# A change to a kernel

A Trainium2 kernel in raw Bass. Each change is traced through the code before it is run; then its result is given, and at the end why.

## The inputs

The reference program's inputs, by name, type and shape:

~~~text
x: float32 [4, 128, 128]
ctx_1024: float32 [4, 2048, 128]
mask_BxS2_if0: int32 [4, 2048]
mask_1x1xSxS2_ik0: int32 [1, 1, 128, 2048]
L0_xattn_Wk: float32 [128, 128]
L0_xattn_bk: float32 [128]
L0_xattn_Wv: float32 [128, 128]
L0_xattn_bv: float32 [128]
L0_xattn_Wq: float32 [128, 128]
L0_xattn_bq: float32 [128]
L0_xattn_Woff: float32 [80, 128]
L0_xattn_boff: float32 [80]
L0_xattn_Wo: float32 [128, 128]
L0_xattn_bo: float32 [128]
L0_attn_Wq: float32 [128, 128]
L0_attn_Wk: float32 [128, 128]
L0_attn_Wv: float32 [128, 128]
L0_attn_Wo: float32 [128, 128]
L0_attn_gn_weight: float32 [128]
L0_attn_gn_bias: float32 [128]
L0_ffn_Wg: float32 [8, 128]
L0_ffn_W1: float32 [8, 512, 128]
L0_ffn_b1: float32 [8, 512]
L0_ffn_Wo: float32 [128, 256]
L0_ffn_bo: float32 [128]
L1_xattn_Wq: float32 [128, 128]
L1_xattn_bq: float32 [128]
L1_xattn_Wk: float32 [128, 128]
L1_xattn_bk: float32 [128]
L1_xattn_Wv: float32 [128, 128]
L1_xattn_bv: float32 [128]
L1_xattn_Wo: float32 [128, 128]
L1_xattn_bo: float32 [128]
L1_attn_attention_mask: bool [2, 256]
L1_attn_ln1_w: float32 [128]
L1_attn_ln1_b: float32 [128]
L1_attn_ln2_w: float32 [128]
L1_attn_ln2_b: float32 [128]
L1_attn_conv_w: float32 [128, 2]
L1_attn_Wq: float32 [128, 64]
L1_attn_Wk: float32 [128, 64]
L1_attn_Wv: float32 [128, 128]
L1_attn_Wg: float32 [128, 128]
L1_attn_Wout: float32 [128, 128]
L1_attn_router_w: float32 [16, 8, 2]
L1_attn_w1: float32 [128, 352]
L1_attn_w3: float32 [128, 352]
L1_attn_w2: float32 [352, 128]
L1_ffn_router_w: float32 [8, 128]
L1_ffn_w1: float32 [8, 128, 512]
L1_ffn_w2: float32 [8, 512, 128]
~~~

## The kernel

This version passes the check below. Parts that the changes do not touch are left out, as marked.

~~~python
from contextlib import ExitStack
import concourse.bass as bass
import numpy as np
from concourse import mybir
F32 = mybir.dt.float32
BF16 = mybir.dt.bfloat16
I32 = mybir.dt.int32
ALU = mybir.AluOpType
ACT = mybir.ActivationFunctionType
AX = mybir.AxisListType
P = 128
B = 4
D = 128
S2 = 2048
H = 16
HD = D // H
NK = 5
E1 = H * NK
QL = 32
NE = 8
# ... lines 21 to 28 left out
TOK = B * P
UNITS = 8
STEPS = UNITS * NK
LEAD = 17
REACH = 31.4
WARM = 13
# ... lines 35 to 38 left out
def constants():
# ... lines 40 to 47 left out
    spot = np.ones((P, P), np.float32)
# ... lines 49 to 52 left out
    fit = np.stack([np.where(rr < 60, np.float32(S2) / np.float32(S2 - 1), 1.0), -1.0 * (term >= 1), -1.0 * (term >= 2)], 1)
# ... lines 54 to 57 left out
    mid = np.where(rr[:, None] < 60, 64 * hf[:, None] + jq // QL * QL + 14.96, odd)
# ... lines 59 to 86 left out
    c["c_rows"] = np.concatenate([t.reshape(-1), tri.reshape(-1)]).astype(np.float32)[None]
# ... lines 88 to 98 stand in the diff
COLS = {n: i for i, n in enumerate(
    ["bq", "gn_w", "gn_b", "x_bq", "x_bk", "eps", "ln1_w", "ln1_b", "conv0", "conv1", "ln2_w", "ln2_b"])}
B1COL = len(COLS)
NCOLS = B1COL + NE * 4
def layouts(i):
    f = lambda n: np.asarray(i[n])
    a = {}
# ... lines 106 to 111 stand in the diff
    wv = f("L0_xattn_Wv").T.reshape(D, H, 1, HD)
    wkv = np.concatenate([wk, wv], 2).reshape(D, 2 * D)
# ... lines 114 to 129 left out
    a["w_f1"] = f("L1_ffn_w1").transpose(1, 0, 2).reshape(D, NE * HID1)
# ... lines 131 to 137 stand in the diff
            f("L1_attn_ln2_w"), f("L1_attn_ln2_b")]
    a["cols"] = np.concatenate([np.stack(cols, 1), f("L0_ffn_b1").reshape(NE * 4, P).T], 1)
    a.update(constants())
    return {k: np.ascontiguousarray(v) for k, v in a.items()}
STAGES = "ABCDEF"
def program(nc, t, out):
    ctx = ExitStack()
    with ctx:
        def sb(name, shape, dt=F32):
            return ctx.enter_context(nc.sbuf_tensor(name, shape, dt))
        def sem(name):
            return ctx.enter_context(nc.semaphore(name))
# ... lines 150 to 156 left out
        pos = sb("pos_sb", [P, S2 // P])
        head16 = sb("head16_sb", [P, H])
# ... lines 159 to 165 stand in the diff
        RSTD = sb("RSTD", [P, B])
# ... lines 167 to 172 stand in the diff
        row = lambda n: rows[:, ROWS[n]]
        col = lambda n: cols[:, COLS[n]:COLS[n] + 1]
        w_a = sb("w_a_sb", [P, 3 * 256])
        wq, woff = w_a[:, 0:D], w_a[:, D:384].rearrange("p (g n) -> p g n", g=4)
        wkv, wo = w_a[:, 384:640], w_a[:, 640:768]
        w_b = sb("w_b_sb", [P, 6 * D])
        w_c = sb("w_c_sb", [P, 8 + 2 * D])
        w_d = sb("w_d_sb", [P, 4 * D])
# ... lines 181 to 193 left out
        SCR = sb("SCR", [P, 5120])
        before_b = room(SCR, 5120)
        KVW = sb("KVW", [P, 2 * B, H, 2, 2 * HD])
# ... lines 197 to 199 left out
        refc, fit, rest1, rest2 = place[:, 0:4], place[:, 4:5], place[:, 5:6], place[:, 6:7]
        loc, mid, pick = place[:, 7:71], place[:, 71:135], place[:, 135:155]
        QpT = before_b([P, TOK])
        Qq = before_b([P, 2, H, 2, HD])
# ... lines 204 to 212 stand in the diff
        SEL = SELH[:, 0:20 * P].rearrange("p (e m) -> p e m", e=20)
        spot = SELH[:, 20 * P:21 * P]
# ... lines 215 to 219 left out
        WIN = first([P, B, 160])
        TAIL = first([P, B, P])
        DEV = first([P, 4, 256])
# ... lines 223 to 249 left out
        after = room(KEEP, 5120)
        w_c1 = later([P, NE * 2 * HID0])
        after_c = room(w_c1, 4096)
        after_a = room(SCR, 5120)
# ... lines 254 to 258 left out
        SCOF = sb("SCO", [P, B * H * NK])[:, :]
        SCO = SCOF.rearrange("p (a g n k) -> p a g n k", a=2, g=4, n=8)
        GSCO = SCOF.rearrange("p (b h k) -> p b h k", b=B, h=H)
        VSF = keep([P, B * H * NK * HD])
        VS = VSF.rearrange("p (a g n d k) -> p a g n d k", a=2, g=4, n=8, d=HD)
# ... lines 264 to 266 left out
        CT = sb("CT", [P, B, D])
        CTA = CT[:, :, :].rearrange("p (a f) n -> p a f n", a=2)
        CTT = sb("CTT", [P, TOK])
# ... lines 270 to 277 left out
        qT = after([P, B, P])
# ... lines 279 to 289 left out
        PR = sb("PR", [P, B, NE])
# ... lines 291 to 306 left out
        MN = sb("MN", [P, B, H])
# ... lines 308 to 313 stand in the diff
        MIX = sb("MIX", [P, 4])
        QK = after_a([P, B, 2, 64])
# ... lines 316 to 318 left out
        GS = after_c([P, B, D])
        LGT = sb("LGT", [P, 2, B, H])
# ... lines 321 to 327 stand in the diff
        OQ = after_c([P, B, D])
        HF = room(decay[:, :, :].rearrange("p h t -> p (h t)"), 2048)([P, 3, TOK])
        BK = ctx.enter_context(nc.psum_tensor("BK", [P, 8, 512], F32))
        bank = lambda i: BK[:, i, :]
        loads = {n: sem("in_" + n) for n in (
            "x", "ident", "rows", "crows", "cols", "w_q", "w_a", "win", "tail", "pos", "sel", "w_b", "w_c",
            "w_c1", "w_d", "w_e", "w_f1", "w_f2", "decay", "flags")}
        dve_chain = sem("dve_chain")
        act_chain = sem("act_chain")
        pool_chain = sem("pool_chain")
        ln_var, ln_rstd, ln_xhat = sem("ln_var"), sem("ln_rstd"), sem("ln_xhat")
        ln_xT_ps, ln_xT = sem("ln_xT_ps"), sem("ln_xT")
# ... lines 340 to 346 stand in the diff
        a_z, a_exp, a_dev, a_sco, a_soft, a_mix, a_ctx = (sem("a_" + n) for n in ("z", "exp", "dev", "sco", "soft", "mix", "ctx"))
        ctx_ready, ctxT_ps, ctxT_ready, proj_ps = (sem(n) for n in ("ctx_ready", "ctxT_ps", "ctxT_ready", "proj_ps"))
        xb_ready, x_ready = sem("xb_ready"), sem("x_ready")
        b_qk_ps, b_v_ps, b_rot, b_v = (sem("b_" + n) for n in ("qk_ps", "v_ps", "rot", "v"))
# ... lines 351 to 355 left out
        d_mb, d_q_ps, d_q, d_blk, d_s_ps, d_mx, d_mn, d_exp = (
            sem("d_" + n) for n in ("mb", "q_ps", "q", "blk", "s_ps", "mx", "mn", "exp"))
        d_pT_ps, d_pT, d_pT2, d_o_ps, d_om = (sem("d_" + n) for n in ("pT_ps", "pT", "pT2", "o_ps", "om"))
# ... lines 359 to 362 left out
        flag_rows, flag_sum, flag_a, flag_d = (sem("flag_" + n) for n in ("rows", "sum", "a", "d"))
# ... lines 364 to 366 left out
        ga_ge, ga_d_ps, ga_abs, ga_w, ga_samp, ga_add, ga_exp, ga_ctx = (
            sem("ga_" + n) for n in ("ge", "d_ps", "abs", "w", "samp", "add", "exp", "ctx"))
        ga_zero = sem("ga_zero")
        gd_in, gd_mask, gd_m0, gd_kv_ps, gd_k, gd_v = (sem("gd_" + n) for n in ("in", "mask", "m0", "kv_ps", "k", "v"))
        gd_q, gd_s_ps, gd_chain, gd_neg, gd_exp, gd_tr, gd_p, gd_o_ps, gd_o, gd_oT_ps, gd_oT = (
# ... lines 372 to 380 stand in the diff
            done = len([q for q in before if (q in "CF") == (before[-1] in "CF")])
            if before[-1] in "CF":
                eng.wait_ge(e_sum, 2 * NE * done - 1 + half)
            else:
                eng.wait_ge(x_ready, 2 * done - 1 + half)
# ... lines 386 to 396 left out
        def vcopy(act, v):
            act.wait_ge(a_prod, v + 1)
            act.activation(VS[:, v // 4, v % 4].rearrange("p n d k -> p n d k"),
# ... lines 400 to 406 stand in the diff
        hbank = lambda u: bank(HBANKS[u % 6])
# ... lines 408 to 410 left out
        def _(sp):
# ... lines 412 to 424 stand in the diff
            load(head16[:, :], t["c_head16"], "flags")
            load(mtail[:, :], t["mask_q"][:, S2 - P:S2], "flags")
# ... lines 427 to 458 left out
        def _(pool):
            chain = [0]
            def settle(ins):
# ... lines 462 to 469 stand in the diff
            def power(n):
                for h in range(2):
# ... lines 472 to 507 stand in the diff
                    power(LN_C if s == "C" else LN_F)
                if s == "D":
                    pool.wait_ge(b_o_ps, 4)
                    pool.wait_ge(kd_ready, 1)
                    for b in range(B):
                        pool.tensor_tensor(QB[:, 0, 4 * b:4 * b + 4, :], kTd[:, b, :].unsqueeze(1).to_broadcast([P, 4, P]),
                                           head[:, :].unsqueeze(2).to_broadcast([P, 4, P]), ALU.mult).then_inc(d_blk, 1)
# ... lines 515 to 517 left out
                    pool.memset(own(ONEH[:, :, :]), 1.0).then_inc(d_blk, 1)
# ... lines 519 to 530 stand in the diff
                    q2 = Q2[:, :, :, :].rearrange("p b a n -> p (b a n)")
# ... lines 532 to 541 left out
        def _(act):
            chain = [0]
            def settle(ins):
                chain[0] += 1
                ins.then_inc(act_chain, 1)
                act.wait_ge(act_chain, chain[0])
# ... lines 548 to 584 stand in the diff
                        if v >= 4:
                            act.wait_ge(a_tr_ps, v - 3)
                        act.activation(SK[:, v % 4, :, 64 * i:64 * i + 64].rearrange("p k (j q) -> p j k q", j=2),
                                       bank(sample_bank(n))[:, 0:2 * NK * QL].rearrange("p (j k q) -> p j k q", j=2, k=NK),
                                       ACT.Copy).then_inc(a_sk, 1)
                    def exponentials(w):
# ... lines 591 to 597 stand in the diff
                        if v >= 2 and k == 0:
# ... lines 599 to 606 stand in the diff
# ... lines 607 to 614 left out
                    with act.If(flagged(act, flag_a, FAI)):
                        with act.Fori(0, B * (S2 // P) * E1) as n:
                            act.wait_ge(ga_d_ps, n + 2)
# ... lines 618 to 624 stand in the diff
                    act.activation(wv_mid[:, :], BK[:, 4, 0:D], ACT.Copy).then_inc(b_v, 1)
                    tail()
                    norm_T(LN_B, 7)
                    act.wait_ge(b_v_ps, 2)
                    act.activation(own(VZ), bank(4).rearrange("p (i j d) -> p i j d", i=16, j=4), ACT.Copy).then_inc(b_v, 1)
# ... lines 630 to 678 left out
                    def turned(b):
                        for g in (0, 2):
                            n = 4 * b + g
                            act.wait_ge(d_pT_ps, n + 1)
                            if b >= 2 and g == 0:
                                act.wait_ge(d_o_ps, b - 1)
                            act.activation(PT[:, b % 2, 4 * g:4 * g + 4, :], bank(4), ACT.Copy).then_inc(d_pT, 1)
# ... lines 686 to 731 left out
        def _(dve):
            chain = [0]
            def settle(ins):
                chain[0] += 1
                ins.then_inc(dve_chain, 1)
                dve.wait_ge(dve_chain, chain[0])
# ... lines 738 to 774 left out
            def mixing_weights():
# ... lines 776 to 778 left out
# ... lines 779 to 795 stand in the diff
                shape[axis] = n
                return v.to_broadcast(shape)
            dve.memset(KVW[0:64, :, :, 1, :], 0.0)
            dve.wait_ge(loads["x"], 16)
# ... lines 800 to 805 left out
            def tail():
                dve.wait_ge(loads["flags"], 80)
# ... lines 808 to 811 left out
# ... lines 812 to 818 stand in the diff
                dve.wait_ge(flag_sum, 2)
                dve.tensor_copy(FDI[:, :], BK[0:1, 0, 0:1]).then_inc(flag_d, 1)
            for s in STAGES:
                if s == "A":
# ... lines 823 to 829 left out
                    def split(g):
                        settle(dve.tensor_scalar(YW, Y[:, g, :], 0.0, -1.0, ALU.is_lt, ALU.mult))
                        settle(dve.scalar_tensor_tensor(out=IX, in0=Y[:, g, :], scalar=fit, in1=YW, op0=ALU.mult, op1=ALU.add))
                        settle(dve.tensor_copy(HI, IX))
                        settle(dve.scalar_tensor_tensor(out=REM, in0=HI, scalar=rest1, in1=IX, op0=ALU.mult, op1=ALU.add))
                        settle(dve.tensor_copy(MD, REM))
                        dve.scalar_tensor_tensor(out=R[:, g, :], in0=MD, scalar=rest2, in1=REM, op0=ALU.mult, op1=ALU.add)\
                           .then_inc(a_r, 1)
                    settle(positions(0))
# ... lines 839 to 855 stand in the diff
                        dve.wait_ge(loads["flags"], 64)
                        settle(dve.tensor_reduce(FLA[:, 0:1], MKB[:, :, :], AX.XY, ALU.max, apply_absolute_value=True))
# ... lines 858 to 870 stand in the diff
                    def soften(w, step):
                        a, g = w // 2, 2 * (w % 2)
                        z = SCO[:, a, g:g + 2].rearrange("p g n k -> p (g n) k")
                        m1, m2 = (v[:, :, :].rearrange("p b h -> p (b h)")[:, 16 * w:16 * w + 16] for v in (SM1, SM2))
                        if step == 0:
                            dve.wait_ge(a_sco, 2 * w + 2)
                            dve.tensor_reduce(m1, z, AX.X, ALU.min).then_inc(a_soft, 1)
                        if step == 1:
                            dve.wait_ge(a_soft, 4 * w + 1)
                            dve.tensor_tensor(z, z, over(m1, NK, 2), ALU.subtract).then_inc(a_z, 1)
                        if step == 2:
                            dve.wait_ge(a_exp, w + 1)
                            dve.tensor_reduce(m1, z, AX.X, ALU.add).then_inc(a_soft, 1)
                        if step == 3:
                            dve.wait_ge(a_soft, 4 * w + 2)
                            dve.reciprocal(m2, m1).then_inc(a_soft, 1)
                        if step == 4:
# ... lines 888 to 899 stand in the diff
                                    ins = dve.tensor_reduce(CTA[:, a, f, 32 * i:32 * i + 32].rearrange("p (h d) -> p h d", h=4),
                                                            VS[:, a, i].rearrange("p (h f) d k -> p f h d k", f=2)[:, f],
                                                            AX.X, ALU.add)
# ... lines 903 to 920 stand in the diff
                            score(v - 2)
                        if v >= 3 and v % 2 and k in (1, 2):
                            soften((v - 3) // 2, k - 1)
                        if v >= 4 and v % 2 == 0 and k < 3:
# ... lines 925 to 936 stand in the diff
# ... lines 937 to 972 left out
                                dve.tensor_tensor(GKV, BK[:, 7, 0:2 * D], row("bkv"), ALU.add).then_inc(ga_kv, 1)
# ... lines 974 to 1017 left out
                        for a in range(2):
                            ins = dve.tensor_copy(GU[:, 256 * a:256 * a + 256].rearrange("p (f c n) -> p f c n", f=2, c=2),
                                                  bank(6)[:, 256 * a:256 * a + 256].rearrange("p (c f n) -> p f c n", f=2, c=2))
# ... lines 1021 to 1028 stand in the diff
                    norm(LN_B, X, XH)
                    dve.wait_ge(loads["decay"], 64)
# ... lines 1031 to 1058 left out
                if s in "CF":
# ... lines 1060 to 1071 left out
                    other, own = over(PR[:, :, :], NE, 2), over(PR[:, :, :], NE, 3)
# ... lines 1073 to 1079 stand in the diff
                    settle(dve.tensor_reduce(RK[:, :, :], CMP[:, :, :, :], AX.X, ALU.add))
# ... lines 1081 to 1091 left out
                            ins = dve.scalar_tensor_tensor(out=X[:, b, :], in0=row("ff_bo"), scalar=S1[:, b:b + 1],
                                                           in1=X[:, b, :], op0=ALU.mult, op1=ALU.add)
# ... lines 1094 to 1124 left out
                if s == "D":
# ... lines 1126 to 1140 left out
                    def turned(b, g):
                        dve.wait_ge(d_pT_ps, 4 * b + g + 1)
                        if b >= 2 and g == 1:
                            dve.wait_ge(d_o_ps, b - 1)
                        dve.tensor_copy(PT[:, b % 2, 4 * g:4 * g + 4, :], bank(5).rearrange("p (h t) -> p h t", h=4)).then_inc(d_pT2, 1)
# ... lines 1146 to 1167 left out
                    with dve.If(flagged(dve, flag_d, FDI)):
# ... lines 1169 to 1176 left out
                        with dve.Fori(0, B) as b:
# ... lines 1178 to 1199 left out
                                                  None, ALU.mult).then_inc(gd_o, 1)
# ... lines 1201 to 1208 stand in the diff
                    dve.wait_ge(ln_xT_ps, xT_count(LN_E))
# ... lines 1210 to 1289 left out
        def _(pe):
# ... lines 1291 to 1299 left out
            def stay_warm(bk, n=WARM):
                for _ in range(n):
                    pe.matmul(BK[:, bk, 0:P], ident[:, :], ident[:, :], start=True, stop=True)
            def project(w, banks=(7, 5)):
                for b in range(B):
# ... lines 1305 to 1312 stand in the diff
                                   ident[:, :])
            ins.then_inc(ln_xT_ps, 1)
            def tail():
                pe.wait_ge(loads["w_d"], 16)
# ... lines 1317 to 1322 left out
            for s in STAGES:
                if s == "A":
                    def half_of(v, a, f):
# ... lines 1326 to 1354 stand in the diff
                        a, g = v // 4, v % 4
# ... lines 1356 to 1362 stand in the diff
                        ins.then_inc(a_ix_ps, 1)
# ... lines 1364 to 1380 left out
                    def back(v):
                        pe.wait_ge(a_sk, 2 * v + 2)
                        if v:
                            pe.wait_ge(a_vs, v)
                            pe.wait_ge(a_prod, v)
                        else:
                            pe.wait_ge(a_qq, 1)
                            pe.wait_ge(kvw_ready, 4)
                        if v == 5:
                            pe.wait_ge(flag_rows, 1)
                            pe.matmul(BK[0:1, 6, 256:257], FLA[:, :], ones[:, 0:1], start=True, stop=True).then_inc(flag_sum, 1)
                        for k in range(NK):
                            ins = pe.transpose(BK[:, 5 + k // 4, k % 4 * P:k % 4 * P + P], SK[:, v % 4, k, :], ident[:, :])
                        ins.then_inc(a_tr_ps, 1)
                    pe.wait_ge(a_sel, 1)
# ... lines 1396 to 1417 stand in the diff
                        pe.wait_ge(ga_once, 1)
                        pe.matmul(BK[:, 0, 0:B], ones[:, :], GSM[:, 3, :], start=True, stop=True).then_inc(ga_once_ps, 1)
# ... lines 1420 to 1445 left out
                        for i in range(4):
# ... lines 1447 to 1455 stand in the diff
                    pe.wait_ge(proj_ps, 2)
# ... lines 1457 to 1551 left out
                if s == "D":
# ... lines 1553 to 1604 left out
                    with pe.If(flagged(pe, flag_d, FDI)):
# ... lines 1606 to 1608 left out
                        with pe.Fori(0, B) as b:
# ... lines 1610 to 1637 left out
# ... lines 1638 to 1645 stand in the diff
                    pe.wait_ge(ln_xT, xT_count(LN_E))
                    pe.wait_ge(loads["w_e"], 64)
                    pe.wait_ge(l_mix, 1)
                    for b in range(B):
                        ins = pe.matmul(BK[:, b, 0:WE_O], XT[:, b * P:(b + 1) * P], w_e[:, 0:WE_O], start=True, stop=True)
# ... lines 1651 to 1657 stand in the diff
                    pe.wait_ge(ln_xT, xT_count(LN_E2))
                    for j, (o, w) in enumerate(FFT):
                        for c in range(2):
                            bk = j if c == 0 else (3, 4, 6)[j]
# ... lines 1662 to 1682 left out
~~~

## The check

Each version is built for the chip and then run in the instruction-level simulator with its race detector on. The run must end, and the outputs must be finite and agree with the reference within bounds. A version can fail by a data race, a semaphore race, a deadlock, NaN or inf, wrong values, a read of memory that it has not written, or a refusal by the build. The simulator fills memory that was never written with NaN and refuses most reads of bytes that still belong to an earlier tile. The race detector takes semaphore waits and drains, with what follows from them, as order. Queue order serves between TensorE's matmuls and transposes, except in the row-tile case below; on another engine it does not order a compute instruction's write after an earlier compute instruction's read, whatever the distance. It also counts as data races, when nothing orders them, two engines on one PSUM bank and 32-partition quadrant, reads included; two matmuls from different row tiles of one tiling mode into one bank and quadrant; and two Pool instructions in which different Q7 cores both read or both write the same 16 partitions, the cores being counted from each operand's start partition. A wait on an engine's compute instruction covers its earlier compute instructions. Most reads of SBUF or PSUM bytes last written under another tensor's name are refused, padding included.

## Change 1, to the kernel above

~~~diff
--- before.py
+++ after.py
@@ -88,11 +88,11 @@
     return c
 ROWS = {}
 _at = 0
-for _n, _w in (("bkv", 256), ("bq", D), ("bo", D), ("ff_bo", D), ("x_bv", D), ("x_bo", D), ("rw", 2 * D)):
+for _n, _w in (("bkv", 256), ("bq", D), ("bo", D), ("x_bo", D), ("ff_bo", D), ("x_bv", D), ("rw", 2 * D)):
     ROWS[_n] = slice(_at, _at + _w)
     _at += _w
 NROWS = _at
-EARLY = ROWS["bo"].stop
+EARLY = ROWS["x_bo"].stop
 ROPE1 = slice(0, 1024)
 BEFORE = slice(1024, 1088)
 WE_R, WE_G, WE_O, WE_FF = 256, 288, 416, 544
@@ -106,6 +106,8 @@
     a["x"] = f("x").transpose(1, 0, 2)
     ctxT = f("ctx_1024").transpose(2, 0, 1)
     a["ctxT"] = ctxT
+    a["win"] = np.concatenate([ctxT[:, :, S2 - LEAD:], ctxT[:, :, 0:160 - LEAD]], 2)
+    a["tail"] = ctxT[:, :, S2 - P:]
     a["mask_b"] = f("mask_BxS2_if0").astype(np.int32)
     a["mask_q"] = f("mask_1x1xSxS2_ik0")[0, 0].astype(np.int32)
     wk = f("L0_xattn_Wk").T.reshape(D, H, 1, HD)
@@ -131,7 +133,7 @@
     a["w_f2"] = f("L1_ffn_w2").reshape(NE, 4, P, D).transpose(2, 0, 1, 3).reshape(P, NE * 4 * D)
     bkv = np.concatenate([f("L0_xattn_bk").reshape(H, 1, HD), f("L0_xattn_bv").reshape(H, 1, HD)], 1)
     cw = f("L1_attn_conv_w").T
-    a["rows"] = np.concatenate([bkv.reshape(-1), f("L0_xattn_bq"), f("L0_xattn_bo"), f("L0_ffn_bo"), f("L1_xattn_bv"), f("L1_xattn_bo"),
+    a["rows"] = np.concatenate([bkv.reshape(-1), f("L0_xattn_bq"), f("L0_xattn_bo"), f("L1_xattn_bo"), f("L0_ffn_bo"), f("L1_xattn_bv"),
                                 f("L1_attn_router_w").transpose(2, 0, 1).reshape(-1)])[None]
     cols = [f("L0_xattn_bq"), f("L0_attn_gn_weight"), f("L0_attn_gn_bias"), f("L1_xattn_bq"), f("L1_xattn_bk"),
             np.full(D, EPS, np.float32), f("L1_attn_ln1_w"), f("L1_attn_ln1_b"), cw[0], cw[1],
@@ -159,7 +161,6 @@
         X = sb("X", [P, B, D])
         XH = sb("XH", [P, B, D])
         XT = sb("XT", [P, TOK])
-        XB = sb("XB", [P, B, D])
         STAT = sb("STAT", [P, B, 6])
         MV = sb("MV", [P, B, 2])
         VE = sb("VE", [P, B])
@@ -167,6 +168,7 @@
         MHALF = sb("MHALF", [P, B])
         ident = sb("ident", [P, P])
         rows = sb("rows_sb", [P, NROWS])
+        bias_row = sb("bias_row", [1, EARLY])
         crows = sb("crows_sb", [P, 1088])
         cols = sb("cols_sb", [P, NCOLS])
         head = sb("head_sb", [P, 4])
@@ -204,9 +206,8 @@
         Y = before_b([P, 4, 256])
         by_b = lambda v: v.rearrange("p (b n) -> p b n", b=B)
         YW, IX, REM = before_b([P, 256]), before_b([P, 256]), before_b([P, 256])
-        YW2, IX2, REM2 = before_b([P, 256]), before_b([P, 256]), before_b([P, 256])
-        BFS = before_b([P, 512]).bitcast(BF16)
-        HI, MD, HI2, MD2 = (BFS[:, 256 * i:256 * i + 256] for i in range(4))
+        BFS = before_b([P, 256]).bitcast(BF16)
+        HI, MD = BFS[:, 0:256], BFS[:, 256:512]
         R = sb("R", [P, 4, 256], BF16)
         SELR = sb("SELR", [P, 2048])
         SELH = SELR[:, :].bitcast(BF16)
@@ -308,6 +309,7 @@
         ones = sb("ones", [P, P])
         VMD = after([P, 16, P])
         XN = after_c([P, B, D])
+        XB = after_c([P, B, D])
         HT = after_c([P, TOK])
         VEX = sb("VEX", [P, B])
         RSTDX = sb("RSTDX", [P, B])
@@ -321,7 +323,7 @@
         LGE = sb("LGE", [P, 2, B, H])
         PDT = after_a([P, 10, 64])
         NS = after_a([P, B, H])
-        OH = sb("OH", [P, B, H])
+        OH = after_a([P, B, H])
         SMM = after_a([P, 10, H])
         DT = after_a([P, 10, H])
         OO = after_c([P, B, D])
@@ -340,7 +342,7 @@
         consts_ready = sem("consts_ready")
         kvw_ps, kvw_ready = sem("kvw_ps"), sem("kvw_ready")
         kd_ps, kd_ready, vd_ready = sem("kd_ps"), sem("kd_ready"), sem("vd_ready")
-        a_q_ps, a_qT, a_qq, a_off_ps, a_y, a_r, a_r2 = (sem("a_" + n) for n in ("q_ps", "qT", "qq", "off_ps", "y", "r", "r2"))
+        a_q_ps, a_qT, a_qq, a_off_ps, a_y, a_r = (sem("a_" + n) for n in ("q_ps", "qT", "qq", "off_ps", "y", "r"))
         a_sel = sem("a_sel")
         a_ix_ps, a_abs, a_w = sem("a_ix_ps"), sem("a_abs"), sem("a_w")
         a_samp_ps, a_sk, a_tr_ps, a_prod, a_vs = (sem("a_" + n) for n in ("samp_ps", "sk", "tr_ps", "prod", "vs"))
@@ -372,9 +374,8 @@
             sem("gd_" + n) for n in ("q", "s_ps", "chain", "neg", "exp", "tr", "p", "o_ps", "o", "oT_ps", "oT"))
         stored = sem("stored")
         PROJ = "ABDE"
-        BIASED = "ADE"
+        BIASED = "E"
         FFNS = "CF"
-        CTXT = "AE"
         nx = {s: i for i, s in enumerate(STAGES)}
         def stages_done(eng, n, half=1):
             before = STAGES[:n]
@@ -400,7 +401,7 @@
                            transposed_unit()[:, :, :, HD:2 * HD].rearrange("p k n d -> p n d k"), ACT.Copy).then_inc(a_vs, 1)
         sbank = lambda t: bank((0, 1, 2, 7)[t % 4])
         off_at = lambda g: bank((5, 6, 6, 4)[g])[:, g // 2 % 2 * 256:g // 2 % 2 * 256 + 256]
-        WBANKS = (3, 6, 4, 5)
+        WBANKS = (3, 7, 4, 5)
         def halves_of(bk0, bk1):
             return [BK[:, bk, 256 * h:256 * h + 256].rearrange("p (b n) -> p b n", b=2) for h, bk in enumerate((bk0, bk1))]
         HBANKS = (0, 1, 2, 3, 6, 7)
@@ -412,13 +413,12 @@
             def load(dst, src, s):
                 sp.dma_start(dst, src).then_inc(loads[s], 16)
             load(X[:, :, :], t["x"], "x")
-            load(WIN[:, :, 0:LEAD], t["ctxT"][:, :, S2 - LEAD:S2], "win")
-            load(WIN[:, :, LEAD:160], t["ctxT"][:, :, 0:160 - LEAD], "win")
             load(w_a[:, 0:384], t["w_a"][:, 0:384], "w_q")
             load(place[:, :], t["c_place"], "pos")
+            load(WIN[:, :, :], t["win"], "win")
             load(boff[:, :], t["boff"], "pos")
             load(w_d[:, :], t["w_d"], "w_d")
-            load(TAIL[:, :, :], t["ctxT"][:, :, S2 - P:S2], "tail")
+            load(TAIL[:, :, :], t["tail"], "tail")
             load(rows[:, EARLY:], t["rows"][:, EARLY:].to_broadcast([P, NROWS - EARLY]), "crows")
             load(MKB[:, :, :], t["mask_b"].rearrange("b (p j) -> p b j", p=P), "flags")
             load(pos[:, :], t["c_pos"], "flags")
@@ -462,8 +462,8 @@
                 chain[0] += 1
                 ins.then_inc(pool_chain, 1)
                 pool.wait_ge(pool_chain, chain[0])
+            pool.memset(ones[:, :], 1.0).then_inc(consts_ready, 1)
             pool.memset(MHALF[:, :], -0.5).then_inc(consts_ready, 1)
-            pool.memset(ones[:, :], 1.0).then_inc(consts_ready, 1)
             pool.wait_ge(consts_ready, 2)
             pool.memset(KVW[64:128, :, :, 0, :], 0.0).then_inc(consts_ready, 1)
             pool.wait_ge(consts_ready, 3)
@@ -472,36 +472,8 @@
                     pool.wait_ge(ln_var, 2 * n + 1 + h)
                     pair = slice(2 * h, 2 * h + 2)
                     pool.tensor_tensor(RSTD[:, pair], VE[:, pair], MHALF[:, pair], ALU.pow).then_inc(ln_rstd, 1)
-            def with_bias(n, name):
-                stages_done(pool, n) if n else pool.wait_ge(loads["x"], 16)
-                pool.wait_ge(loads["rows"], 16) if name == "bo" else pool.wait_ge(loads["crows"], 32)
-                pool.tensor_tensor(XB[:, :, :], X[:, :, :], row(name).unsqueeze(1).to_broadcast([P, B, D]),
-                                   ALU.add).then_inc(xb_ready, 1)
             power(LN_A)
             for s in STAGES:
-                if s == "A":
-                    for g in (1, 3):
-                        pool.wait_ge(a_y, g)
-                        settle(pool.tensor_scalar(YW2, Y[:, g, :], 0.0, -1.0, ALU.is_lt, ALU.mult))
-                        settle(pool.tensor_scalar(IX2, Y[:, g, :], fit, None, ALU.mult))
-                        settle(pool.tensor_tensor(IX2, IX2, YW2, ALU.add))
-                        settle(pool.tensor_copy(HI2, IX2))
-                        settle(pool.tensor_scalar(REM2, HI2, rest1, None, ALU.mult))
-                        settle(pool.tensor_tensor(REM2, REM2, IX2, ALU.add))
-                        settle(pool.tensor_copy(MD2, REM2))
-                        settle(pool.tensor_scalar(IX2, MD2, rest2, None, ALU.mult))
-                        pool.tensor_tensor(R[:, g, :], IX2, REM2, ALU.add).then_inc(a_r2, 1)
-                    pool.tensor_tensor(DEV.rearrange("p g (b n) -> p (g b) n", b=B), Y.rearrange("p g (b n) -> p (g b) n", b=B),
-                                       mid.unsqueeze(1).to_broadcast([P, 4 * B, 64]), ALU.subtract).then_inc(a_dev, 1)
-                    with_bias(nx[s], "bo")
-                    for w in range(2):
-                        a, g = w // 2, 2 * (w % 2)
-                        pool.wait_ge(a_soft, 4 * w + 4)
-                        pool.wait_ge(a_vs, 2 * w + 2)
-                        for i in (g, g + 1):
-                            v = VS[:, a, i]
-                            ins = pool.tensor_tensor(v, v, SCO[:, a, i].unsqueeze(2).to_broadcast([P, 8, HD, NK]), ALU.mult)
-                        ins.then_inc(a_mix, 1)
                 if s == "B":
                     power(LN_B)
                 if s in "CF":
@@ -519,12 +491,11 @@
                     pool.tensor_copy(own(VMD), vd[:, :, :].rearrange("p b (g j d) -> p (b g) j d", g=4, j=4))\
                         .then_inc(d_blk, 1)
                     power(LN_D)
-                    with_bias(nx[s], "x_bo")
                 if s == "E":
                     power(LN_E)
                     pool.wait_ge(l_vex, 1)
                     pool.tensor_tensor(RSTDX[:, :], VEX[:, :], MHALF[:, :], ALU.pow).then_inc(l_rstdx, 1)
-                    pool.wait_ge(loads["crows"], 32)
+                    pool.wait_ge(loads["crows"], 48)
                     pool.wait_ge(l_qkv, 3)
                     cs = crows[:, ROPE1].rearrange("p (a n) -> p a n", a=2)
                     qk = QK[:, :, :, :].rearrange("p b a n -> p (b a n)")
@@ -548,37 +519,45 @@
             def load(dst, src, s):
                 act.dma_start(dst, src).then_inc(loads[s], 16)
             load(ident[:, :], t["c_ident"], "ident")
+            load(bias_row[:, :], t["rows"][:, 0:EARLY], "rows")
             load(w_a[:, 384:768], t["w_a"][:, 384:768], "w_a")
+            load(spot, t["c_sel"].bitcast(BF16), "sel")
             load(cols[:, :], t["cols"], "cols")
-            load(spot, t["c_sel"].bitcast(BF16), "sel")
-            load(rows[:, 0:EARLY], t["rows"][:, 0:EARLY].to_broadcast([P, EARLY]), "rows")
+            load(rows[:, 0:EARLY], t["rows"][:, 0:EARLY].to_broadcast([P, EARLY]), "crows")
             def norm_T(n, bk):
                 act.wait_ge(ln_xT_ps, xT_count(n))
                 act.activation(XT[:, :], bank(bk), ACT.Copy).then_inc(ln_xT, 1)
             def ctx_T(s, bk):
-                k = CTXT.index(s)
-                act.wait_ge(ctxT_ps, k + 1)
-                act.activation(CTT[:, :], bank(bk), ACT.Copy, scale=-0.5 if s == "A" else 1.0).then_inc(ctxT_ready, 1)
+                if s == "A":
+                    for h in range(2):
+                        act.wait_ge(ctxT_ps, h + 1)
+                        act.activation(CTT[:, 256 * h:256 * h + 256], BK[:, bk[h], 256 * h:256 * h + 256], ACT.Copy, scale=-0.5)\
+                           .then_inc(ctxT_ready, 1)
+                else:
+                    act.wait_ge(ctxT_ps, 3)
+                    act.activation(CTT[:, :], bank(bk), ACT.Copy).then_inc(ctxT_ready, 1)
             def tail():
                 act.wait_ge(kd_ps, 1)
                 act.activation(kTd[:, :, :], bank(3), ACT.Identity, bias=col("x_bk")).then_inc(kd_ready, 1)
+            def kv_windows(b):
+                act.wait_ge(kvw_ps, b + 1)
+                for f in range(2):
+                    half = slice(64 * f, 64 * f + 64)
+                    ins = act.activation(KVW[half, 2 * b:2 * b + 2, :, f, :],
+                                         bank(WBANKS[b])[half].rearrange("p (j h n) -> p j h n", j=2, h=H), ACT.Copy)
+                ins.then_inc(kvw_ready, 1)
             for s in STAGES:
                 if s == "A":
                     norm_T(LN_A, 0)
                     act.wait_ge(loads["cols"], 16)
                     act.wait_ge(a_q_ps, 1)
                     act.activation(QpT[:, :], bank(1), ACT.Identity, bias=col("bq")).then_inc(a_qT, 1)
+                    kv_windows(0)
+                    kv_windows(1)
                     load(rope0[:, :, :], t["c_rope0"], "decay")
                     load(group[:, :], t["c_group"], "decay")
                     load(decay[:, :, :], t["c_decay"], "decay")
                     load(crows[:, :], t["c_rows"].to_broadcast([P, 1088]), "crows")
-                    def kv_windows(b):
-                        act.wait_ge(kvw_ps, b + 1)
-                        for f in range(2):
-                            half = slice(64 * f, 64 * f + 64)
-                            ins = act.activation(KVW[half, 2 * b:2 * b + 2, :, f, :],
-                                                 bank(WBANKS[b])[half].rearrange("p (j h n) -> p j h n", j=2, h=H), ACT.Copy)
-                        ins.then_inc(kvw_ready, 1)
                     def evac(v, i):
                         n = 2 * v + i
                         act.wait_ge(a_samp_ps, n + 1)
@@ -591,7 +570,6 @@
                         act.wait_ge(a_z, w + 1)
                         z = SCO[:, w // 2, 2 * (w % 2):2 * (w % 2) + 2].rearrange("p g n k -> p (g n k)")
                         act.activation(z, z, ACT.Exp, scale=float(-0.5 / np.sqrt(HD))).then_inc(a_exp, 1)
-                    kv_windows(0)
                     for u in range(STEPS):
                         v, k = u // NK, u % NK
                         act.wait_ge(a_ix_ps, u + 1)
@@ -599,8 +577,8 @@
                             act.wait_ge(a_samp_ps, 2 * (v - 1))
                         act.activation(WT[:, v % 2, :, :, k, :], sbank(u).rearrange("p (h u q) -> p h u q", h=4, u=4), ACT.Abs)\
                            .then_inc(a_abs, 1)
-                        if u in (1, 2, 3):
-                            kv_windows(u)
+                        if u in (1, 3):
+                            kv_windows(2 + u // 2)
                         if v >= 1 and k in (2, 3):
                             evac(v - 1, k - 2)
                         if v >= 2 and k == 0:
@@ -618,7 +596,7 @@
                             act.activation(GW, BK[:, 0, 0:P], ACT.Abs, bias=GPOS).then_inc(ga_abs, 1)
                         act.wait_ge(ga_once, 2)
                         act.activation(SCOF, SCOF, ACT.Exp).then_inc(ga_exp, 1)
-                    ctx_T("A", 6)
+                    ctx_T("A", (3, 4))
                 if s == "B":
                     settle(act.activation(VZ, ident[:, :].unsqueeze(1).to_broadcast([P, 16, P]), ACT.Copy, scale=0.0))
                     act.wait_ge(b_v_ps, 1)
@@ -779,17 +757,17 @@
                 settle(dve.tensor_scalar(MIX[:, 2:4], wb, c0, None, ALU.mult))
                 dve.tensor_tensor(MIX[:, 3:4], MIX[:, 3:4], MIX[:, 1:2], ALU.add)
                 dve.wait_ge(loads["w_e"], 64)
-                dve.wait_ge(loads["crows"], 32)
+                dve.wait_ge(loads["crows"], 48)
                 rw = rows[:, ROWS["rw"]].rearrange("p (r n) -> p r n", r=2)
                 settle(dve.tensor_tensor(HF[:, 0:2, 0:D], over(w_e[:, D:2 * D], 2), rw, ALU.mult))
                 dve.tensor_reduce(w_e[:, WE_R:WE_G].rearrange("p (r h) -> p r h", r=2),
                                   HF[:, 0:2, 0:D].rearrange("p r (h d) -> p r h d", h=H), AX.X, ALU.add).then_inc(l_mix, 1)
                 dve.wait_ge(l_mix, 1)
-            def residual(s, other):
+            def residual(s, other, banks=(7, 5)):
                 for h in range(2):
                     pair = slice(2 * h, 2 * h + 2)
                     dve.wait_ge(proj_ps, 2 * PROJ.index(s) + 1 + h)
-                    dve.tensor_tensor(X[:, pair, :], halves_of(7, 5)[h], other[:, pair, :], ALU.add).then_inc(x_ready, 1)
+                    dve.tensor_tensor(X[:, pair, :], halves_of(*banks)[h], other[:, pair, :], ALU.add).then_inc(x_ready, 1)
             def over(ap, n, axis=1):
                 v = ap.unsqueeze(axis)
                 shape = list(v.shape)
@@ -812,7 +790,7 @@
                 dve.tensor_tensor(FLD[:, 0:1], GNA[:, 0:1], GNA[:, 1:2], ALU.max).then_inc(flag_rows, 1)
             def tail_values():
                 dve.wait_ge(kd_ps, 2)
-                dve.wait_ge(loads["crows"], 32)
+                dve.wait_ge(loads["crows"], 48)
                 dve.tensor_tensor(vd[:, :, :], bank(6).rearrange("p (b n) -> p b n", b=B), over(row("x_bv"), B),
                                   ALU.add).then_inc(vd_ready, 1)
             def tail_flag():
@@ -839,17 +817,18 @@
                     split(0)
                     for g in (1, 2, 3):
                         positions(g).then_inc(a_y, 1)
-                    dve.wait_ge(a_y, 2)
+                    dve.wait_ge(a_y, 3)
+                    split(1)
                     def queries():
-                        dve.wait_ge(loads["rows"], 16)
                         dve.wait_ge(a_q_ps, 2)
                         for a in range(2):
-                            ins = dve.tensor_tensor(
+                            ins = dve.tensor_copy(
                                 Qq[:, a].rearrange("p h f d -> p f h d"),
-                                bank(6)[:, 256 * a:256 * a + 256].rearrange("p (f h d) -> p f h d", f=2, h=H),
-                                over(row("bq").rearrange("p (h d) -> p h d", h=H), 2), ALU.add)
+                                bank(6)[:, 256 * a:256 * a + 256].rearrange("p (f h d) -> p f h d", f=2, h=H))
                         ins.then_inc(a_qq, 1)
                     def reach():
+                        dve.tensor_tensor(DEV.rearrange("p g (b n) -> p (g b) n", b=B), Y.rearrange("p g (b n) -> p (g b) n", b=B),
+                                          over(mid, 4 * B), ALU.subtract).then_inc(a_dev, 1)
                         dve.wait_ge(a_dev, 1)
                         settle(dve.tensor_reduce(VM[:, :], DEV, AX.XY, ALU.max, apply_absolute_value=True))
                     def uncovered():
@@ -858,13 +837,15 @@
                         settle(dve.tensor_scalar(FLA[:, 0:1], FLA[:, 0:1], 0.0, None, ALU.not_equal))
                         settle(dve.tensor_scalar(GNA[:, 0:1], VM[:, :], REACH, None, ALU.is_gt))
                         dve.tensor_tensor(FLA[:, 0:1], FLA[:, 0:1], GNA[:, 0:1], ALU.max).then_inc(flag_rows, 1)
-                    def score(v):
+                    def products(v):
                         dve.wait_ge(a_tr_ps, v + 1)
                         src = transposed_unit()[:, :, :, 0:HD]
                         G = v % 4
                         qv = Qq[:, v // 4, 4 * G:4 * G + 4].rearrange("p h f d -> p (h f) d")
                         dve.wait_ge(a_sco, v) if v else dve.wait_ge(a_qq, 1)
                         dve.tensor_tensor(PRD[:, :, :, :], src, over(qv, NK), ALU.mult).then_inc(a_prod, 1)
+                    def score(v):
+                        G = v % 4
                         dve.wait_ge(a_prod, v + 1)
                         dve.tensor_reduce(SCO[:, v // 4, G], PRD[:, :, :, :].rearrange("p k n d -> p n k d"),
                                           AX.X, ALU.add).then_inc(a_sco, 1)
@@ -888,12 +869,11 @@
                             dve.wait_ge(a_soft, 4 * w + 3)
                             dve.tensor_tensor(z, z, over(m2, NK, 2), ALU.mult).then_inc(a_soft, 1)
                         if step == 5:
-                            if w >= 2:
-                                dve.wait_ge(a_soft, 4 * w + 4)
-                                dve.wait_ge(a_vs, 2 * w + 2)
-                                for i in (g, g + 1):
-                                    ins = dve.tensor_tensor(VS[:, a, i], VS[:, a, i], over(SCO[:, a, i], HD, 2), ALU.mult)
-                                ins.then_inc(a_mix, 1)
+                            dve.wait_ge(a_soft, 4 * w + 4)
+                            dve.wait_ge(a_vs, 2 * w + 2)
+                            for i in (g, g + 1):
+                                ins = dve.tensor_tensor(VS[:, a, i], VS[:, a, i], over(SCO[:, a, i], HD, 2), ALU.mult)
+                            ins.then_inc(a_mix, 1)
                             dve.wait_ge(a_mix, w + 1)
                             for i in (g, g + 1):
                                 for f in range(2):
@@ -903,18 +883,22 @@
                             ins.then_inc(a_ctx, 1)
                     for u in range(STEPS):
                         v, k = u // NK, u % NK
+                        if v >= 2 and k == 0:
+                            products(v - 2)
                         dve.wait_ge(a_abs, u + 1)
                         w = WT[:, v % 2, :, :, k, :]
                         dve.tensor_scalar(w, w, 1.0, -1.0, ALU.min, ALU.add).then_inc(a_w, 1)
-                        if u == 2:
+                        if u == 3:
                             split(2)
                         if u == 5:
                             queries()
+                        if u == 8:
+                            split(3)
                         if u == 18:
                             reach()
                         if u == 23:
                             uncovered()
-                        if u == 35:
+                        if u == 38:
                             dve.wait_ge(flag_sum, 1)
                             dve.tensor_copy(FAI[:, :], BK[0:1, 6, 256:257]).then_inc(flag_a, 1)
                         if v >= 2 and k == 0:
@@ -925,12 +909,15 @@
                             soften((v - 4) // 2, 2 + k)
                         if v >= 5 and v % 2 and k == 3:
                             soften((v - 5) // 2, 5)
+                    products(6)
                     score(6)
-                    for step in range(2, 6):
+                    for step in range(2, 5):
                         soften(2, step)
+                    products(7)
                     score(7)
                     soften(3, 0)
                     soften(3, 1)
+                    soften(2, 5)
                     for step in range(2, 6):
                         soften(3, step)
                     with dve.If(flagged(dve, flag_a, FAI)):
@@ -1021,8 +1008,7 @@
                         ins.then_inc(ga_ctx, 1)
                         dve.wait_ge(ga_once_ps, 4)
                         dve.tensor_copy(CT[:, :, :], by_b(bank(4))).then_inc(ga_ctx, 1)
-                    dve.wait_ge(xb_ready, 1)
-                    residual("A", XB)
+                    residual("A", X)
                 if s == "B":
                     stats(LN_B, X, of_stage(s))
                     tail_values()
@@ -1073,7 +1059,7 @@
                     dve.tensor_tensor(CMP[:, :, :, :], other, own, ALU.is_gt)
                     settle(dve.tensor_tensor(CMQ[:, :, :, :], other, own, ALU.is_equal))
                     if not k:
-                        dve.wait_ge(loads["crows"], 32)
+                        dve.wait_ge(loads["crows"], 48)
                     before = crows[:, BEFORE].rearrange("p (e f) -> p e f", e=NE)
                     settle(dve.tensor_tensor(CMQ[:, :, :, :], CMQ[:, :, :, :], over(before, B), ALU.mult))
                     settle(dve.tensor_tensor(CMP[:, :, :, :], CMP[:, :, :, :], CMQ[:, :, :, :], ALU.add))
@@ -1201,8 +1187,7 @@
                             dve.wait_ge(gd_oT_ps, b + 1)
                             dve.tensor_copy(CTT[:, bass.ds(b * P, P)], BK[:, 1, 0:P]).then_inc(gd_oT, 1)
                         dve.wait_ge(gd_oT, 1 + B)
-                    dve.wait_ge(xb_ready, BIASED.index("D") + 1)
-                    residual("D", XB)
+                    residual("D", X, (0, 1))
                 if s == "E":
                     stats(LN_E, X, of_stage(s))
                     norm(LN_E, X, XH)
@@ -1305,8 +1290,16 @@
                     ins = pe.matmul(BK[:, banks[b // 2], b * P:(b + 1) * P], CTT[:, b * P:(b + 1) * P], w, start=True, stop=True)
                     if b % 2:
                         ins.then_inc(proj_ps, 1)
+            def add_row(dst, row1, n, stop=False):
+                pe.matmul(dst, ones[0:1, :], row1.unsqueeze(1).to_broadcast([1, n, D]), start=True, stop=stop)
+            def project_half(w, h, bk):
+                for b in (2 * h, 2 * h + 1):
+                    ins = pe.matmul(BK[:, bk, b * P:(b + 1) * P], CTT[:, b * P:(b + 1) * P], w, start=False, stop=(b % 2 == 1))
+                ins.then_inc(proj_ps, 1)
+            pe.wait_ge(consts_ready, 1)
+            for _ in range(17):
+                pe.matmul(BK[:, 2, 0:P], ones[:, :], ones[:, :], start=True, stop=True)
             pe.wait_ge(loads["ident"], 16)
-            stay_warm(2, 8)
             for b in range(B):
                 pe.wait_ge(ln_xhat, xhat_count(LN_A) - 3 + b)
                 ins = pe.transpose(bank(0).rearrange("p (a f c n) -> p a c f n", a=2, f=2, c=2)[:, b // 2, b % 2], XH[:, b, :],
@@ -1326,29 +1319,32 @@
                         return v.rearrange("p (a c f n) -> p a c f n", a=2, c=2, f=2)[:, a, :, f, :]
                     def kv_windows(b):
                         dst = bank(WBANKS[b])
-                        pe.matmul(dst.rearrange("p (j n) -> p j n", j=2), ident[:, 0:1].to_broadcast([P, P]),
-                                  row("bkv").unsqueeze(1).to_broadcast([P, 2, 2 * D]), start=True, stop=False)
+                        pe.matmul(dst.rearrange("p (j n) -> p j n", j=2), ones[0:1, :],
+                                  bias_row[:, ROWS["bkv"]].unsqueeze(1).to_broadcast([1, 2, 2 * D]), start=True, stop=False)
                         for j in range(2):
                             ins = pe.matmul(dst[:, 2 * D * j:2 * D * j + 2 * D], WIN[:, b, QL * j:QL * j + P],
                                             wkv, start=False, stop=(j == 1))
                         ins.then_inc(kvw_ps, 1)
+                    pe.wait_ge(loads["rows"], 16)
+                    pe.wait_ge(loads["w_a"], 16)
+                    pe.wait_ge(loads["win"], 16)
+                    kv_windows(0)
                     pe.wait_ge(loads["w_q"], 16)
                     pe.wait_ge(ln_xT, xT_count(LN_A))
                     pe.matmul(bank(1), wq, XT[:, :], start=True, stop=True).then_inc(a_q_ps, 1)
+                    kv_windows(1)
                     pe.wait_ge(a_qT, 1)
                     for g in range(4):
                         for f in range(2):
                             ins = pe.matmul(off_at(g)[64 * f:64 * f + 64], woff[:, g, :],
                                             QpT.rearrange("p (a f m) -> p a f m", a=2, f=2)[:, :, f, :], start=True, stop=True)
                         ins.then_inc(a_off_ps, 1)
-                    pe.wait_ge(loads["rows"], 16)
-                    pe.wait_ge(loads["w_a"], 16)
-                    pe.wait_ge(loads["win"], 32)
-                    kv_windows(0)
                     def queries():
-                        pe.wait_ge(kvw_ready, 2)
+                        pe.wait_ge(a_y, 2)
+                        pe.matmul(bank(6).rearrange("p (i n) -> p i n", i=4), ones[0:1, :],
+                                  bias_row[:, ROWS["bq"]].unsqueeze(1).to_broadcast([1, 4, D]), start=True, stop=False)
                         for i in range(4):
-                            ins = pe.matmul(BK[:, 6, i * P:(i + 1) * P], XT[:, i * P:(i + 1) * P], wq, start=True, stop=True)
+                            ins = pe.matmul(BK[:, 6, i * P:(i + 1) * P], XT[:, i * P:(i + 1) * P], wq, start=False, stop=(i == 3))
                         ins.then_inc(a_q_ps, 1)
                     def spread(u):
                         v, k = u // NK, u % NK
@@ -1356,7 +1352,9 @@
                         if u >= 4:
                             pe.wait_ge(a_abs, u - 3)
                         if k == 0 and a == 0:
-                            pe.wait_ge(a_r2 if g % 2 else a_r, g // 2 + 1)
+                            pe.wait_ge(a_r, g + 1)
+                        if u == 3:
+                            pe.wait_ge(kvw_ready, 2)
                         for h in range(4):
                             ins = pe.matmul(sbank(u)[:, h * P:(h + 1) * P], SEL[:, NK * h + k, :], R[:, g, a * P:(a + 1) * P],
                                             start=True, stop=True)
@@ -1396,22 +1394,23 @@
                     for u in range(STEPS):
                         v, k = u // NK, u % NK
                         spread(u)
-                        if u in (1, 2, 3):
-                            pe.wait_ge(a_y, (2, 3, 3)[u - 1])
-                            kv_windows(u)
+                        if v >= 2 and k == 0:
+                            back(v - 2)
+                        if u in (1, 3):
+                            pe.wait_ge(a_y, 3)
+                            kv_windows(2 + u // 2)
                         if u == 4:
                             queries()
                         if v >= 1 and k in (1, 2):
                             sample(v - 1, k - 1)
-                        if v >= 1 and k == 4:
-                            back(v - 1)
+                    back(6)
                     sample(7, 0)
                     sample(7, 1)
                     back(7)
-                    def turned():
-                        pe.wait_ge(a_ctx, 4)
-                        for i in range(4):
-                            ins = pe.transpose(half_of(bank(6), i // 2, i % 2), CT[:, i, :], ident[:, :])
+                    def turned(h):
+                        pe.wait_ge(a_ctx, 2 * h + 2)
+                        for i in (2 * h, 2 * h + 1):
+                            ins = pe.transpose(half_of(bank(3 + h), i // 2, i % 2), CT[:, i, :], ident[:, :])
                         ins.then_inc(ctxT_ps, 1)
                     with pe.If(flagged(pe, flag_a, FAI)):
                         pe.sem_inc(ga_kv_ps, 1)
@@ -1447,9 +1446,22 @@
                             ins = pe.transpose(BK[:, 4, i * P:(i + 1) * P], GU[:, i * P:(i + 1) * P], ident[:, :])
                         ins.then_inc(ga_once_ps, 1)
                         pe.wait_ge(ga_ctx, 3)
-                    turned()
+                    pe.wait_ge(a_abs, STEPS)
+                    add_row(halves_of(7, 5)[0], bias_row[:, ROWS["bo"]], 2)
+                    pe.wait_ge(a_sk, 16)
+                    turned(0)
+                    pe.wait_ge(a_vs, UNITS)
+                    pe.wait_ge(a_prod, UNITS)
+                    add_row(halves_of(7, 5)[1], bias_row[:, ROWS["bo"]], 2)
                     pe.wait_ge(ctxT_ready, 1)
-                    project(wo)
+                    project_half(wo, 0, 7)
+                    pe.wait_ge(a_soft, 15)
+                    stay_warm(2, 4)
+                    pe.wait_ge(a_mix, 4)
+                    stay_warm(2, 3)
+                    turned(1)
+                    pe.wait_ge(ctxT_ready, 2)
+                    project_half(wo, 1, 5)
                 if s == "B":
                     pe.wait_ge(loads["w_b"], 16)
                     pe.wait_ge(loads["decay"], 64)
@@ -1638,8 +1650,12 @@
                             pe.wait_ge(gd_o, 1 + b * H + H)
                             pe.transpose(BK[:, 1, 0:P], GO, ident[:, :]).then_inc(gd_oT_ps, 1)
                         pe.wait_ge(gd_oT, 1 + B)
-                    pe.wait_ge(d_om, 4)
-                    project(w_d[:, 3 * D:4 * D])
+                    pe.wait_ge(d_exp, 4 * B)
+                    for h in range(2):
+                        add_row(halves_of(0, 1)[h], bias_row[:, ROWS["x_bo"]], 2)
+                    for h in range(2):
+                        pe.wait_ge(d_om, 2 * h + 2)
+                        project_half(w_d[:, 3 * D:4 * D], h, h)
                 if s == "E":
                     stay_warm(3)
                     norm_T(LN_E, 7)
@@ -1651,7 +1667,7 @@
                     ins.then_inc(l_qkv_ps, 1)
                     pe.wait_ge(ctx_ready, 1)
                     transposes(CT, 7, ctxT_ps)
-                    pe.wait_ge(ctxT_ready, len([q for q in STAGES if q in "AE"]))
+                    pe.wait_ge(ctxT_ready, 3)
                     project(w_e[:, WE_O:WE_FF], (6, 7))
                     stay_warm(3)
                     norm_T(LN_E2, 5)
~~~

### Trace

1. Hunks in order.
- ROWS reordered; EARLY becomes x_bo.stop = 256+3·128 = 640.
- New inputs "win" and "tail"; a["rows"] reordered to match.
- XB moves to after_c, OH to after_a; bias_row [1,640] is new; YW2, IX2, REM2, HI2 and MD2 go.
- a_r2 goes. BIASED="E". CTXT goes.
- WBANKS becomes (3,7,4,5).
- SP queue: one win load.
- Pool: ones is set before MHALF; the splits, DEV, with_bias and a_mix work are removed; crows waits become 48.
- ACT queue: bias_row on "rows", rows[:,0:EARLY] on "crows"; ctx_T in halves; kv_windows(0), (1) early, then at u = 1, 3.
- DVE: splits 0 to 3, queries as a copy, DEV, products split from score, flag copy at u==38 instead of 35, soften step 5 for all w, new epilogue, residuals from X.
- PE: add_row, project_half, warm matmuls on ones, kv_windows through bias_row, back(v-2) at k==0 instead of back(v-1) at k==4, turned in halves, D projection into banks 0 and 1.

2. Rows. The order of ROWS (bkv, bq, bo, x_bo, ff_bo, x_bv, rw) equals that of a["rows"]. "crows" receives three loads: the SP late rows, the ACT early rows and the ACT crows, giving 48. The printed waits of 32 all become 48. bias_row is [1,640], written from t["rows"][:, 0:EARLY], and PE waits loads["rows"] 16 before kv_windows(0). That wait precedes every bias_row read. Closed for `bias_row`.

3. Start-up. Pool's first instruction is `pool.memset(ones[:, :], 1.0).then_inc(consts_ready, 1)`, and PE waits consts_ready 1. Can MHALF's memset meet that wait instead? Both are on the Pool queue in FIFO order, and MHALF comes second with no wait between. A different-core completion order is conceivable, but the semaphore fires on completion of an instruction and the Trainium skill's "GPSIMD Engine Reference" has each core finish its share of N before N+1. So the first count is that of ones. Closed.

4. Window banks. kv_windows(0) writes bank 3 and kv_windows(1) bank 7. Offsets use bank 5 low, bank 6 low and high, and bank 4 high. At u=1 window 2 takes bank 4 after a_y 3, when positions(3) has read it. At u=3 window 3 takes bank 5, read by the settled positions(0). sbank(3) is bank 7; spread(3) waits kvw_ready 2, which is ACT's copies of windows 0 and 1. Queries at u=4 take bank 6 after a_y 2, which is g=1 and g=2. Closed.

5. Splits. a_r counts 1 to 4 for g = 0, 1, 2, 3. spread(5) for v=1 needs a_r 2, done before the loop; v=2 (u=10) needs a_r 3, made at u==3; v=3 (u=15) needs a_r 4, made at u==8. No cycle. YW, IX and REM are reused after settles; the last R instruction of a split reads MD and REM while the next split first writes YW and settles. That settle waits for a later DVE instruction and so covers the earlier one.

6. Products and back. At u=10, PE spreads step 10 and then runs back(0), needing a_sk 2 (ACT u=8). DVE runs products(0), waiting a_tr_ps 1, before its a_abs 11. At u=35, back(5) needs a_sk 12, a_vs 5, a_prod 5 (products(4), u=30) and flag_rows 1 (u=23). At the end, back(6) needs a_prod 6, made by products(5) at u=35. No deadlock. PRD: products(v) waits a_sco v, so the previous reduction is done.

7. Flag read. back(5) issues `pe.matmul(BK[0:1, 6, 256:257], ...).then_inc(flag_sum, 1)`. DVE at u==38 waits flag_sum 1 and runs `dve.tensor_copy(FAI[:, :], BK[0:1, 6, 256:257])`. back(5)'s own transposes are covered, since products(5) already waited a_tr_ps 6. What keeps the next writer of bank 6 after this read? That writer is back(6), whose k=4 transpose goes to BK[:, 5+1, 0:128], bank 6, all quadrants.

8. Waits of PE up to back(6):
- spread(39) waits a_abs 36.
- sample(6,·) ran at u = 36, 37 on weights of steps 30 to 34; its waits are in left-out lines, but it needs no result later than a_w 35.
- back(6) waits a_sk 14, a_vs 6 and a_prod 6.
- a_prod 6 comes from products(5) at DVE u=35, before the u=38 copy.
- a_vs 6 is ACT's vcopy(5), which waits a_prod 6.
- a_sk 14 is ACT's evac(6,1) at its u=38, after a_samp_ps 14 and a_tr_ps 3.

9. Can ACT carry a later DVE order? Its exponentials wait a_z; a_z 3 is incremented by soften(2,1) at DVE u=37, still before the copy. a_z 4 comes only after products(7), behind back(6). After the copy DVE signals a_mix 2 and a_ctx 2 (soften(1,5) at u=38) and a_w 40 at u=39; the first printed PE waits on a_ctx and a_mix come after the loop in turned and the warm lines, and a_w 40 is needed by sample(7), issued after back(6). Nothing orders the copy before back(6).

10. Compare the earlier code. back(5) ran at u=34; DVE copied at u==35, and in the same step the later score(5) made a_prod 6. back(6) waited a_prod 6, so the copy was covered. Splitting products ahead and moving the copy to 38 loses that cover. The columns are disjoint (256 against 0 to 127), but one bank and quadrant 0 is shared, which by the check and by the Trainium skill's "PSUM — Partial Sum Buffer" is a collision. The timing is close too: a_abs 39 frees DVE and a_sk 14 frees PE shortly after.

11. Remaining places. End of A: bank 7's add_row waits a_abs 40; bank 3 waits a_sk 16; bank 5 waits a_vs 8 and a_prod 8. Each half has its own start in its own bank. In D, banks 0 and 1 wait d_exp 16; their other readers are partly in left-out lines. The sizes of after_c are partly left out; XB adds 512 columns. The "flags" counts are unchanged.

12. Forecast: the earliest and firmest fault is the unordered pair on bank 6, quadrant 0, DVE's flag copy at u=38 against PE's back(6). It is missing from the semaphore order on every schedule, so a data race report is expected.

Verdict before the run: it fails with a data race (chance of passing: 7 in 100).

### Result

The version failed with a data race.

~~~text
PsumBankConflict: PSUM bank conflict (core 0): PE WRITE(BK) and the earlier DVE READ(BK) both use PSUM bank 6, partitions 0-31, and nothing orders them: the earlier instruction is DVE instruction #123 and engine PE is only synchronized with DVE instructions through #115.
Prior Instruction I-1020 : DVE TensorCopy wait:S[flag_sum]>=1 out=[dt.int32@FAI_set:[[1, 1], [1, 1]]] in=[dt.float32@BK_set+3328:[[4096, 1], [1, 1]]]  update:S[flag_a]++1
Current Instruction I-2536 :  PE Matmult out=[dt.float32@BK_set+3072:[[4096, 128], [1, 128]]] in=[dt.float32@ident_set:[[128, 128], [1, 128]], dt.float32@KEEP_set+1792:[[5120, 128], [1, 128]]] start_tensor_calc=True stop_tensor_calc=True is_transpose=True tile_size=(128, 128) tile_position=(0, 0)  update:S[a_tr_ps]++1
~~~

## Trying a fix

Trace steps 7 to 10 found it. DVE instruction #123 (I-1020) is the u==38 copy at BK offset 3328, bank 6 column 256; I-2536 is `back(6)`'s k=4 transpose at 3072. PE knows DVE only through #115. The copy's own `flag_a` must gate `back(6)`.

~~~diff
--- before.py
+++ after.py
@@ -1404,4 +1404,5 @@
                         if v >= 1 and k in (1, 2):
                             sample(v - 1, k - 1)
+                    pe.wait_ge(flag_a, 1)
                     back(6)
                     sample(7, 0)
~~~

`flag_a` reaches 1 when the copy completes, so bank 6 is read before `back(6)` writes. No cycle appears: the copy needs `flag_sum` from `back(5)` and `a_abs` 39, whose `spread(38)` PE has already issued; `soften(2, 0)` and `soften(2, 1)` need only score 5. Keeping u==38 likely also keeps the copy after `vcopy(5)`, which reads bank 6. The residual risk is a hidden later fault in A's end, D's banks or moved tiles. Chance of passing: 85 in 100.

The patched version passed the check.

The run confirms that `pe.wait_ge(flag_a, 1)` closes the pair and that no fault hidden behind it fails the check; the patched version was not run on a chip. The patch cures the fault: the wait is on the read itself. It gives up any start of `back(6)` before the copy ends. The same wait could stand inside `back` for v == 6. The forecast's word on `vcopy(5)` is a guess at left-out lines.

## Why change 1 failed

The rule is in the check: two engines on one PSUM bank and 32-partition quadrant need an order, and disjoint columns give none. In the passing kernel the copy at u==35 preceded `score(5)`, which then made a_prod 6, so `back(6)`, by waiting a_prod 6, waited for the copy too. Here `products(5)` makes that count at u=35, ahead of the copy. On a chip this is harmful if the two accesses overlap: the Trainium skill's "PSUM — Partial Sum Buffer" gives a collision error, and the read can return wrong data, even at disjoint columns.

The trace in hindsight. The forecast was right. Steps 7 to 10 decided it, and their recounts hold: a_sk 14 at ACT's u=38, a_prod 6 at DVE's u=35, a_z 3 at u=37, `back(5)` formerly at u=34. The claim in step 8 about the waits of `sample` rested on left-out lines; the message's #115 bears it out. The other bank moves and the shared `after_c` space in steps 4 and 11 drew no complaint in the patched version, which carries them unchanged.

To carry over. When a change splits or moves the instruction whose semaphore a later bank writer waits on, or moves a PSUM read in the program, check that the read still precedes a compute instruction of its engine whose increment the writer waits on, directly or through another engine; otherwise give the writer a wait on the read itself or on a later compute instruction of the reading engine.
